# A change to a kernel

A Trainium2 kernel in raw Bass. Each change is traced through the code before it is run; then its result is given, and at the end why.

## The inputs

From the reference program:

~~~python
kernel_name = 'mk_early_fusion_d1_tok_img512_r4_7e329e'
~~~

The reference program's inputs, by name, type and shape:

~~~text
x: float32 [8, 1, 128, 128]
txt: float32 [8, 128, 128]
L0_tok_W1_w: float32 [128, 256]
L0_tok_W1_b: float32 [128]
L0_tok_W1_sw: float32 [128, 256]
L0_tok_W1_sb: float32 [128]
L0_tok_W2_w: float32 [128, 256]
L0_tok_W2_b: float32 [128]
L0_tok_W2_sw: float32 [128, 256]
L0_tok_W2_sb: float32 [128]
L0_tok_W3_w: float32 [128, 128]
L0_tok_W3_b: float32 [128]
L0_tok_eps_in1: float32 [256]
L0_tok_eps_out1: float32 [128]
L0_tok_eps_in2: float32 [256]
L0_tok_eps_out2: float32 [128]
L0_attn_Wq: float32 [128, 256]
L0_attn_bq: float32 [256]
L0_attn_Wk: float32 [128, 256]
L0_attn_bk: float32 [256]
L0_attn_Wv: float32 [128, 128]
L0_attn_bv: float32 [128]
L0_ffn_gate_w: float32 [8, 128]
L0_ffn_w1: float32 [8, 512, 128]
L0_ffn_w2: float32 [8, 128, 512]
L0_ffn_w3: float32 [8, 512, 128]
L0_ffn_sw1: float32 [512, 128]
L0_ffn_sw2: float32 [128, 512]
~~~

## The kernel

This version passes the check below. Parts that the changes do not touch are left out, as marked.

~~~python
import math
import numpy as np
import concourse.bass as bass
from concourse import mybir
from contextlib import ExitStack
B, IMG_SIDE, PATCH = 8, 128, 16
SIDE = IMG_SIDE // PATCH
N_IMG, N_TXT = SIDE * SIDE, 128
SEQ = N_IMG + N_TXT
D = 128
T = B * SEQ // 128
PAIRS = B // 2
TJ = 3
PT = TJ * 128
HEADS, DH = 8, 16
HS = 2 * HEADS
HSC = 8
LAM = 0.5
KC = PATCH * PATCH // 128
E, I = 8, 512
IC = I // 128
SLOT_TILES = (B * SEQ + E * 127) // 128
EPS = 1e-5
NPART = 3
Q_PARTS = (0, 1, 2, 0, 1, 0)
K_PARTS = (2, 1, 0, 1, 0, 0)
Q_COPIES = ((48, 0, 32), (80, 0, 16))
K_COPIES = ((48, 16, 32), (80, 32, 16))
SROWS = 16 * len(K_PARTS)
SHALF = SEQ - 128
# ... lines 31 to 35 left out
T_EARLY = 6
NO_TOKEN = 4096.0
# ... lines 38 to 44 stand in the diff
        out[name] = slice(at, at + n)
        at += n
    return out, at
def build_kernel(nc, xT, txt, wn, npack, rows, wpack, cpack, w13, w2, out):
    F32, BF16 = mybir.dt.float32, mybir.dt.bfloat16
    I32, U32 = mybir.dt.int32, mybir.dt.uint32
    ALU, ACT, AX = mybir.AluOpType, mybir.ActivationFunctionType, mybir.AxisListType
# ... lines 52 to 56 left out
    ctx = ExitStack()
    with ctx:
        def sb(name, shape, dt=F32):
# ... lines 60 to 66 stand in the diff
        words = stacks[:, :].bitcast(F32)
        free_q = words[:, 4 * SF:5 * SF]
# ... lines 69 to 79 left out
        def W(name):
            return wp_sb[:, WC[name]]
        def C(name):
            return c_sb[:, CC[name]]
        def N(name):
            return np_sb[:, NC_[name]]
        ident = C("ident")
# ... lines 87 to 89 left out
        wq_s = sb("wq_s", [128, 2 * D])
        hv = sb("hv", [128, T])
        wt = free_k[:, 2048:2304].rearrange("p (c n) -> p c n", c=KC)
        w1n = free_k[:, 2304:2560].rearrange("p (c n) -> p c n", c=KC)
# ... lines 94 to 99 stand in the diff
        gm = free_q[:, 1024:1536]
        ex = free_q[:, 1536:2048]
        mu = free_q[:, 2048:2560]
        mr = free_q[:, 2560:3072]
        h = sb("h", [128, T, D])
        hn = sb("hn", [128, T, XW])
        hnT = sb("hnT", [128, T * 128])
        stats = sb("stats", [128, T, 6])
        mv = sb("mv", [128, T, 2])
# ... lines 109 to 112 left out
        NF = 4
        NW = 3
        f_ring = sb("f_ring", [128, NF, PT])
        r1, r1v = sb("r1", [128, PT]), sb("r1v", [128, PT])
        parts = sb("parts", [128, NF, NPART, PT], BF16)
# ... lines 118 to 120 left out
        q_st, k_st = [[stacks[:, (2 * i + m) * 2 * SF:(2 * i + m + 1) * 2 * SF].rearrange("p (g t) -> p g t", g=HS) for i in range(NST)] for m in range(2)]
        vaug = sb("vaug", [128, T, HEADS, 32])
        smax = sb("smax", [128, 2, TJ, HS])
        mx_r = sb("mx_r", [128, TJ, HSC])
        mx_s = sb("mx_s", [128, 2, TJ, NPART, HSC], BF16)
# ... lines 126 to 131 stand in the diff
        o2 = sb("o2", [128, TJ * D])
        lg = sb("lg", [128, T, E])
# ... lines 134 to 161 left out
        def carve(where, *shape):
            space, at = spaces[where]
# ... lines 164 to 177 left out
        assert spaces["stack"][1] <= 2 * SF and spaces["exp"][1] <= 2 * GH * 2 * SEQ
        ld_x, ld_xr, ld_wn, ld_rows, ld_wp, ld_c, ld_id, ld_np = [sem(f"ld_{n}") for n in ("x", "xr", "wn", "rows", "wp", "c", "id", "np")]
# ... lines 180 to 192 stand in the diff
        hn_ready, hn_act = sem("hn_ready"), sem("hn_act")
        lnb_done = sem("lnb_done")
# ... lines 195 to 201 stand in the diff
        split_done = [sem(f"split_done{i}") for i in range(NF)]
# ... lines 203 to 209 stand in the diff
            i = 2 * (p - 2) + ch - 1
            return (late_max[i], 16) if i >= 0 else (max_ld[p % NST][ch], 16)
        ones_done = sem("ones_done")
        v_done = sem("v_done")
        s_ready, s_max = sem("s_ready"), sem("s_max")
# ... lines 215 to 229 left out
        INIT = 3
        CASTS = 3
# ... lines 232 to 239 stand in the diff
            outs = [("out", p - 1, j) for j in range(TJ)] if p >= 1 else []
            between = [("max", p + 1, 0)] if p + 1 < PAIRS else []
# ... lines 242 to 246 left out
        misc_no = {item: n for n, item in enumerate(misc_order)}
# ... lines 248 to 256 left out
        def mbank(item):
# ... lines 258 to 265 stand in the diff
        ORDER = (0, 2, 1)
        def batches(j):
            return {0: [(0, 128, 0)], 1: [(0, SHALF, 0), (SHALF, 128 - SHALF, 1)], 2: [(0, 128, 1)]}[j]
# ... lines 269 to 283 stand in the diff
            h_txt = h[:, :, :].rearrange("p (a j) d -> p a j d", j=TJ)
# ... lines 285 to 296 left out
            def ones_rows(b):
# ... lines 298 to 316 stand in the diff
                    sp.wait_ge(st_ready, TJ * HEADS * (p - NST + 1))
                for m, st, order in ((0, q_st[b], Q_PARTS), (1, k_st[b], K_PARTS)):
                    r = 4 * p + 2 * ch + m
# ... lines 320 to 326 stand in the diff
                                     parts[:, r % NF, part, :]).then_inc(part_ld[b][ch], 16)
            def copy_blocks(p, ch):
                b = p % NST
                sp.wait_ge(part_ld[b][ch], 16 * 2 * NPART * (p // NST + 1))
# ... lines 331 to 357 stand in the diff
                sp.wait_ge(mx_evac, 2 * p + ch + 1)
                if p >= NST:
                    sp.wait_ge(st_ready, TJ * HEADS * (p - NST + 1))
                sp.dma_start(q_st[p % NST][SROWS:SROWS + NPART, HSC * ch:HSC * (ch + 1), :].rearrange("p g t -> p (g t)"), mx_p[:, ch, :])\
                    .then_inc(max_ld[p % NST][ch], 16)
# ... lines 363 to 398 left out
        def _(pool):
            steps = [0]
            def link(ins):
                steps[0] += 1
                ins.then_inc(pool_step, 1)
                pool.wait_ge(pool_step, steps[0])
            pool.memset(vaug[:, :, :, DH + 1:32], 0.0).then_inc(init_done, 1)
            pool.memset(vaug[:, :, :, DH:DH + 1], 1.0).then_inc(init_done, 1)
            pool.memset(one8[:, :], 1.0).then_inc(init_done, 1)
# ... lines 408 to 422 stand in the diff
            for dst, name in ((ident_b, "ident"), (ones_b, "ones"), (tri_b, "tri")):
                if name == "tri":
                    pool.wait_ge(ld_c, 16)
                pool.tensor_copy(dst[:, :], C(name)).then_inc(cast_done, 1)
# ... lines 427 to 430 left out
            link(pool.tensor_scalar(hnj[:, :, 0, D], hnj[:, :, 0, D], 1.0, float(N_IMG), ALU.mult, ALU.add))
            link(pool.tensor_scalar(hnj[0:N_IMG, :, 1, D], hnj[0:N_IMG, :, 1, D], 1.0, -float(N_TXT), ALU.mult, ALU.add))
# ... lines 433 to 446 stand in the diff
                if p >= NST:
                    pool.wait_ge(st_ready, TJ * HEADS * (p - NST + 1))
# ... lines 449 to 486 left out
        def _(act):
# ... lines 488 to 501 stand in the diff
                    act.activation(hn[:, t, 0:D], h[:, t, :], ACT.Identity, bias=ln_b[:, t:t + 1], scale=rstd[:, t:t + 1]).then_inc(hn_act, 1)
            def copy_hnT(n):
                if n >= PAIRS:
                    act.wait_ge(misc_ready, misc_no[("hnT", 0, n - PAIRS)] + 1)
# ... lines 506 to 508 left out
                src = mbank(("hnT", 0, n - PAIRS)) if n >= PAIRS else bank[(5, 4)[n % 2]]
                act.activation(hnT[:, c:c + PT], src[:, 0:PT], ACT.Copy).then_inc(hnT_done, 1)
            def copy_hnT0_txt():
                act.wait_ge(tr_done, 1)
                act.activation(hnT[:, 0:PT].rearrange("p (j t) -> p j t", j=TJ)[:, 0:TJ:2, :], bank[7][:, 0:256].rearrange("p (j t) -> p j t", j=2), ACT.Copy)\
                    .then_inc(hnT_done, 1)
            def copy_hnT0_img():
                act.wait_ge(tr_done, 2)
# ... lines 517 to 528 stand in the diff
                act.wait_ge(misc_ready, misc_no[item] + 1)
                act.wait_ge(split_done[r % NF], r // NF)
                act.activation(f_ring[:, r % NF, :], mbank(item)[:, 0:PT], ACT.Identity, bias=bias_of(n)).then_inc(f_done, 1)
            def evac_max(p, ch):
                item = ("max", p, ch)
                act.wait_ge(misc_ready, misc_no[item] + 1)
# ... lines 535 to 550 left out
            def evac_av(half, bb):
# ... lines 552 to 554 left out
                act.activation(oT[:, half % 2, :, SEQ * bb:SEQ * (bb + 1)],
                               bank[4 + bb][:, 0:2 * SEQ].rearrange("p (s q) -> p s q", s=2), ACT.Copy).then_inc(av_free[bb], 1)
            exp_gate(0)
            act.wait_ge(ld_wp, 16)
            act.activation(wq_s[:, :], W("wq"), ACT.Copy, scale=DH ** -0.5).then_inc(wq_done, 1)
            exp_gate(1)
# ... lines 561 to 581 stand in the diff
            copy_hnT(3)
# ... lines 583 to 633 left out
        def _(dve):
            steps = [0]
            def link(ins):
                steps[0] += 1
                ins.then_inc(dve_step, 1)
                dve.wait_ge(dve_step, steps[0])
            def step(ins):
                steps[0] += 1
                ins.then_inc(dve_step, 1)
                return steps[0]
# ... lines 644 to 661 left out
            hj = h[:, :, :].rearrange("p (a j) d -> p a j d", j=TJ)
            def ln_stats(ts):
                for t in ts:
                    ins = dve.bn_stats(stats[:, t, :], h[:, t, :])
                link(ins)
                for t in ts:
                    ins = dve.bn_aggr(mv[:, t, :], stats[:, t, :])
                link(ins)
            def ln_rstd(sl):
                link(dve.tensor_scalar(ve[:, sl], mv[:, sl, 1], EPS, None, ALU.add))
                rsqrt(rstd[:, sl], ve[:, sl], ln_u[:, sl])
            def ln_bias(sl):
                dve.scalar_tensor_tensor(ln_b[:, sl], mv[:, sl, 0], -1.0, rstd[:, sl], ALU.mult, ALU.mult).then_inc(lnb_done, 1)
            def ln_apply(ts):
                for t in ts:
                    dve.tensor_scalar(hn[:, t, 0:D], h[:, t, :], mv[:, t, 0:1], rstd[:, t:t + 1], ALU.subtract, ALU.mult)\
                        .then_inc(hn_ready, 1)
            def norm_steps(sl):
                n = step(dve.tensor_scalar(ve[:, sl], mv[:, sl, 1], EPS, None, ALU.add))
                yield
                dve.wait_ge(dve_step, n)
                for ins in rsqrt_steps(rstd[:, sl], ve[:, sl], ln_u[:, sl]):
                    n = step(ins)
                    yield
                    dve.wait_ge(dve_step, n)
# ... lines 687 to 692 stand in the diff
            def noisy_weights(m, wdst, beside=iter(())):
                for kc in range(KC):
# ... lines 695 to 697 left out
                dve.wait_ge(dve_step, n)
# ... lines 699 to 706 left out
            def mish(i, beside=iter(())):
                c = GROUPS[i]
                dve.wait_ge(ex_done, i + 1)
                n = step(dve.scalar_tensor_tensor(mu[:, c], ex[:, c], 2.0, ex[:, c], ALU.add, ALU.mult))
                next(beside, None)
                dve.wait_ge(dve_step, n)
                n = step(dve.tensor_scalar(mr[:, c], mu[:, c], MISH_TOP, 2.0, ALU.min, ALU.add))
                next(beside, None)
                dve.wait_ge(dve_step, n)
                n = step(dve.reciprocal(ex[:, c], mr[:, c]))
                dve.wait_ge(inner_done, i + 1)
                m = step(dve.scalar_tensor_tensor(inner[:, c], tok_bank(i, 0), bn_[:, 0:1], inner[:, c], ALU.add, ALU.mult))
                dve.wait_ge(dve_step, n)
                n = step(dve.scalar_tensor_tensor(mu[:, c], mu[:, c], MISH_TOP, ex[:, c], ALU.min, ALU.mult))
                next(beside, None)
                dve.wait_ge(dve_step, n)
                dve.tensor_tensor(g_sb[:, c], mu[:, c], inner[:, c], ALU.mult).then_inc(act_done, 1)
                next(beside, None)
            def image_tokens(i):
# ... lines 726 to 750 stand in the diff
                dve.wait_ge(s_ready, g + 1)
                if p >= 2 and g % (TJ * HEADS) == 0:
                    dve.wait_ge(mx_split, 2 * (p - 1))
                dve.tensor_reduce(smax[:, p % 2, j, 2 * hd:2 * hd + 2], bank[g % 2][:, 0:2 * SEQ].rearrange("p (s k) -> p s k", s=2),
                                  AX.X, ALU.max, negate=True).then_inc(s_max, 1)
            def split_steps(p, ch):
# ... lines 757 to 761 left out
                src = smax[:, p % 2, :, HSC * ch:HSC * (ch + 1)]
# ... lines 763 to 773 left out
            def out_tile(p, n):
                item = ("out", p, n)
# ... lines 776 to 792 left out
            def choose(i):
# ... lines 794 to 796 left out
                def wide(ap):
                    return ap.rearrange("p (t a) -> p t a", a=1).to_broadcast([128, n, E])
# ... lines 799 to 826 left out
            n = step(dve.tensor_tensor(peb[:, :], C("pe"), rows_sb[:, 0, :], ALU.add))
# ... lines 828 to 834 stand in the diff
                n = step(dve.bn_aggr(mv[:, 1, :], stats[:, 1, :]))
                yield
                dve.wait_ge(dve_step, n)
                yield from norm_steps(slice(1, 2))
            TEXT = (3, 5) + LN_TEXT
            def text_steps():
# ... lines 841 to 851 left out
                dve.wait_ge(dve_step, n)
            text = text_steps()
            for _ in image_norm():
                next(text, None)
            ln_apply((1,))
# ... lines 857 to 878 stand in the diff
                dve.wait_ge(dve_step, n)
                for t in LN_LAST:
                    n = step(dve.bn_aggr(mv[:, t, :], stats[:, t, :]))
                yield
                dve.wait_ge(dve_step, n)
                n = step(dve.tensor_scalar(ve[:, sl], mv[:, sl, 1], EPS, None, ALU.add))
                yield
                dve.wait_ge(dve_step, n)
                for ins in rsqrt_steps(rstd[:, sl], ve[:, sl], ln_u[:, sl]):
                    n = step(ins)
# ... lines 889 to 904 stand in the diff
                        for i in range(TJ):
                            row_max(p + 1, hd, i)
# ... lines 907 to 910 left out
                        if hd % 4 == 3:
                            splitting = split_steps(p + 1, hd // 4)
# ... lines 913 to 1010 left out
            add_base(SLOT_TILES - 1)
# ... lines 1012 to 1017 stand in the diff
            ins.then_inc(eo_mm, 1)
            def gates(i, m):
# ... lines 1020 to 1027 stand in the diff
            def image_tokens(i):
# ... lines 1029 to 1035 stand in the diff
                if n == 1:
                    pe.wait_ge(hn_ready, 2 * TJ)
                    pe.wait_ge(hnT_done, 2)
                elif n < PAIRS:
                    pe.wait_ge(hn_act, len(LN_TEXT) + n - 1)
                else:
                    pe.wait_ge(hn_ready, TJ * (n - PAIRS + 3))
                if n == 3:
                    pe.wait_ge(hnT_done, copies(n - 2))
                if n >= PAIRS:
                    wait_bank(("hnT", 0, n - PAIRS))
                dst = mbank(("hnT", 0, n - PAIRS)) if n >= PAIRS else bank[(5, 4)[n % 2]]
                for i in range(TJ):
                    ins = pe.transpose(dst[:, 128 * i:128 * (i + 1)], hn[:, TJ * (n % PAIRS) + i, 0:D], ident)
                ins.then_inc(misc_ready if n >= PAIRS else tr_done, 1)
# ... lines 1051 to 1055 left out
            def transposes0_img():
                pe.wait_ge(hn_ready, 3)
# ... lines 1058 to 1079 stand in the diff
                item = ("proj", p, n)
                wait_bank(item)
                if n < 4:
                    pe.matmul(mbank(item)[:, 0:PT], weight_of(n), hnT[:, tok], start=True, stop=True).then_inc(misc_ready, 1)
                    return
# ... lines 1085 to 1103 stand in the diff
                                        q_st[p % NST][0:SROWS, 2 * hd + s, 128 * j + r0:128 * j + r0 + rn],
                                        k_st[p % NST][0:SROWS, 2 * hd + s, SEQ * bb:SEQ * (bb + 1)], start=True, stop=True)
                ins.then_inc(s_ready, 1)
            def max_rows(p, ch):
                item = ("max", p, ch)
# ... lines 1109 to 1114 left out
                ins.then_inc(misc_ready, 1)
            def score_t(p, hd, i):
                g = TJ * (HEADS * p + hd) + i
                j = ORDER[i]
# ... lines 1119 to 1126 stand in the diff
                    for r0, rn, bb in batches(j):
                        ins = pe.matmul(bank[2 + g % 2][r0:r0 + rn, SEQ * s:SEQ * (s + 1)],
# ... lines 1129 to 1131 left out
            def weigh(half, u):
# ... lines 1133 to 1140 left out
                for a in range(4):
                    for bb in ((u,) if u < 2 else (0, 1)):
                        j, r0, rn = (2 * u, 0, 128) if u < 2 else (1, SHALF * bb, SHALF)
# ... lines 1144 to 1146 left out
            def out_rows(p, n):
# ... lines 1148 to 1150 left out
                item = ("out", p, n)
# ... lines 1152 to 1179 left out
            def ranks(i):
# ... lines 1181 to 1184 left out
                last = c1 // E - 1
# ... lines 1186 to 1213 left out
            gates(0, 1)
            gates(1, 0)
# ... lines 1216 to 1245 stand in the diff
                    half = 2 * p + hd // 4
                    for i in range(TJ):
# ... lines 1248 to 1265 left out
                    last = p == PAIRS - 1
# ... lines 1267 to 1347 left out
            for t in range(SLOT_TILES):
# ... lines 1349 to 1353 left out
                last = t + 1 == SLOT_TILES
# ... lines 1355 to 1364 left out
def layouts(inputs):
# ... lines 1366 to 1368 left out
    x = a["x"].reshape(B, SIDE, PATCH, SIDE, PATCH).transpose(2, 4, 0, 1, 3).reshape(KC, 128, B * N_IMG).transpose(1, 0, 2)
# ... lines 1370 to 1379 stand in the diff
             sw2=g("ffn_sw2").T.reshape(IC, 128, D).transpose(1, 0, 2).reshape(128, IC * D), gate=g("ffn_gate_w").T)
# ... lines 1381 to 1405 left out
~~~

## The check

Each version is built for the chip and then run in the instruction-level simulator with its race detector on. The run must end, and the outputs must be finite and agree with the reference within bounds. A version can fail by a data race, a semaphore race, a deadlock, NaN or inf, wrong values, a read of memory that it has not written, or a refusal by the build. The simulator fills memory that was never written with NaN and refuses most reads of bytes that still belong to an earlier tile. The race detector takes semaphore waits and drains, with what follows from them, as order. Queue order serves between TensorE's matmuls and transposes, except in the row-tile case below; on another engine it does not order a compute instruction's write after an earlier compute instruction's read, whatever the distance. It also counts as data races, when nothing orders them, two engines on one PSUM bank and 32-partition quadrant, reads included; two matmuls from different row tiles of one tiling mode into one bank and quadrant; and two Pool instructions in which different Q7 cores both read or both write the same 16 partitions, the cores being counted from each operand's start partition. A wait on an engine's compute instruction covers its earlier compute instructions. Most reads of SBUF or PSUM bytes last written under another tensor's name are refused, padding included.

## Change 1, to the kernel above

~~~diff
--- before.py
+++ after.py
@@ -38,7 +38,7 @@
 GROUPS = (slice(0, 2 * N_IMG), slice(2 * N_IMG, 4 * N_IMG), slice(4 * N_IMG, B * N_IMG))
 LN_FIRST, LN_TEXT, LN_LAST = (3, 4, 5), (6, 8, 9, 11), (7, 10)
 MISH_TOP = (math.exp(20.0) + 2.0) * math.exp(20.0)
-N_COLS = dict(ei1=KC, ei2=KC, eo1=1, eo2=1, b1=1, sb1=1, b2=1, sb2=1, bq=2, bk=2)
+N_COLS = dict(ei1=KC, ei2=KC, eo1=1, eo2=1, b1=1, sb1=1, b2=1, sb2=1, bq=2, bk=2, bqw=HS // 4, bkw=HS // 4)
 def columns(cols):
     at, out = 0, {}
     for name, n in cols.items():
@@ -60,7 +60,8 @@
             return ctx.enter_context(nc.sbuf_tensor(name, shape, dt))
         def sem(name):
             return ctx.enter_context(nc.semaphore(name))
-        bank = [ctx.enter_context(nc.psum_tensor(f"bank{i}", [128, 512], F32)) for i in range(8)]
+        s_banks = ctx.enter_context(nc.psum_tensor("s_banks", [128, 4, 512], F32))
+        bank = [s_banks[:, i, :] for i in range(4)] + [ctx.enter_context(nc.psum_tensor(f"bank{i}", [128, 512], F32)) for i in range(4, 8)]
         NST = 3
         SF = HS * PT // 2
         stacks = sb("stacks", [128, 2 * NST * 2 * SF], BF16)
@@ -94,6 +95,7 @@
         w2n = free_k[:, 2560:2816].rearrange("p (c n) -> p c n", c=KC)
         bn_ = sb("bn_", [128, 2])
         bq4 = sb("bq4", [128, 2])
+        bqw4 = sb("bqw4", [128, HS // 4])
         peb = sb("peb", [128, 128])
         g_sb = free_q[:, 0:512]
         inner = free_q[:, 512:1024]
@@ -126,6 +128,7 @@
         mx_p = sb("mx_p", [NPART * HSC, 2, PT], BF16)
         GH = TJ * HEADS // 2
         p_ring = sb("p_ring", [128, 2, GH, 2, SEQ])
+        qk_wide = p_ring[:, 0, :, :, :].rearrange("p g s q -> p (g s q)")[:, 0:2 * (HS // 4) * PT].rearrange("p (m u t) -> p m u t", m=2, u=HS // 4)
         oT = sb("oT", [128, 2, 2, PT])
         rs = sb("rs", [128, TJ, HS])
         o1 = sb("o1", [128, TJ, HS, DH])
@@ -180,13 +183,13 @@
         ld_txt = [sem("ld_txt0"), sem("ld_txt1")]
         cast_done = sem("cast_done")
         wq_done = sem("wq_done")
-        hi0_done, r1_done, mid0_done, mid1_done = [sem(n) for n in ("hi0_done", "r1_done", "mid0_done", "mid1_done")]
+        wide_done, rest_done, hi_act, mid_act = [sem(n) for n in ("wide_done", "rest_done", "hi_act", "mid_act")]
         w_ld, w_cp = sem("w_ld"), sem("w_cp")
         dve_step, pool_step = sem("dve_step"), sem("pool_step")
         diag_done, eo_mm = sem("diag_done"), sem("eo_mm")
         noisy = sem("noisy")
         tok_mm = sem("tok_mm")
-        inner_done = sem("inner_done")
+        inner_done, mr_done, rec_done = sem("inner_done"), sem("mr_done"), sem("rec_done")
         ex_done = sem("ex_done")
         act_done = sem("act_done")
         h_mm = sem("h_mm")
@@ -195,7 +198,7 @@
         tr_done = sem("tr_done")
         hnT_done = sem("hnT_done")
         bq_done = sem("bq_done")
-        misc_ready, misc0_ready = sem("misc_ready"), sem("misc0_ready")
+        misc_ready = sem("misc_ready")
         out_read = sem("out_read")
         f_done = sem("f_done")
         hi_done, mid_done = sem("hi_done"), sem("mid_done")
@@ -203,7 +206,6 @@
         part_ld = [[sem(f"part_ld{i}{c}") for c in range(2)] for i in range(NST)]
         stack_ld = [[sem(f"stack_ld{i}{c}") for c in range(2)] for i in range(NST)]
         max_ld = [[sem(f"max_ld{i}{c}") for c in range(2)] for i in range(NST)]
-        quarter_ld = sem("quarter_ld")
         init_done = sem("init_done")
         late_max = [sem(f"late_max{i}") for i in range(3)]
         def max_loaded(p, ch):
@@ -232,8 +234,9 @@
         STACK_DMAS = len(Q_COPIES) + len(K_COPIES)
         def proj_items(p):
             return [("proj", p, n) for n in range(5)]
-        PROJ0_BANKS = (6, 7, 0, 1)
-        misc_order = [("proj", 0, 4)] + proj_items(1) + [("max", 0, 0)]
+        WIDE = [("wide", u, m) for u in range(HS // 4) for m in range(2)]
+        ROWS0 = [("proj", 0, n) for n in range(5)]
+        misc_order = WIDE[0:2] + ROWS0[0:1] + WIDE[2:4] + ROWS0[1:4] + WIDE[4:6] + ROWS0[4:5] + proj_items(1)[0:2] + WIDE[6:8] + proj_items(1)[2:5] + [("max", 0, 0)]
         for p in range(PAIRS):
             ahead = proj_items(p + 2) if p + 2 < PAIRS else []
             misc_order += ahead[0:2] + [("max", p, 1)] + ahead[2:5]
@@ -258,8 +261,10 @@
             return bank[6 + misc_no[item] % 2]
         def evacuated(item):
             kind, p, n = item
+            if kind == "wide":
+                return wide_done, 2 * p + n + 1
             if kind == "proj":
-                return (f_done, 4 * (p - 1) + n + 1) if n < 4 else (v_done, p + 1)
+                return (f_done, 4 * p + n + 1) if n < 4 else (v_done, p + 1)
             if kind == "hnT":
                 return hnT_done, copies(PAIRS + n)
             return (mx_evac, 2 * p + n + 1) if kind == "max" else (out_read, TJ * p + n + 1)
@@ -269,15 +274,17 @@
         def copies(n):
             return n + 2
         def tok_bank(i, m):
-            at = GROUPS[i].start - (GROUPS[1].start if i else 0)
-            return bank[2 * (i > 0) + m][:, at:at + GROUPS[i].stop - GROUPS[i].start]
-        def part0(eng, m, part):
-            st, order = ((q_st[0], Q_PARTS), (k_st[0], K_PARTS))[m]
-            j = order.index(part)
-            eng.dma_start(st[16 * j:16 * (j + 1), 0:HSC, :].rearrange("p g t -> p (g t)"), parts[:, m, part, :]).then_inc(part_ld[0][0], 16)
-        def copy_quarter(eng, st, to, at, n, first):
-            g = slice(0, HSC // 2) if first else slice(HSC // 2, HSC)
-            eng.dma_start(st[to:to + n, g, :], st[at:at + n, g, :]).then_inc(quarter_ld if first else stack_ld[0][0], 16)
+            if i == 2:
+                return bank[5][:, 256 * m:256 * (m + 1)]
+            return bank[2 * i + m][:, 0:128]
+        ACT_SPLITS = 8
+        def hi_of(r):
+            return (hi_act, r + 1) if r < ACT_SPLITS else (hi_done, r - ACT_SPLITS + 1)
+        def mid_of(r):
+            return (mid_act, r + 1) if r < ACT_SPLITS else (mid_done, r - ACT_SPLITS + 1)
+        def pair0_tile(g):
+            u, i = divmod(g, 2 * TJ)
+            return u, 2 * u + i % 2, i // 2
         block = ctx.enter_context(nc.Block())
         @block.sync
         def _(sp):
@@ -298,19 +305,6 @@
                 v = k_st[b][SROWS:SROWS + NPART, :, :].rearrange("p g t -> p (g t)").rearrange("p (a c) -> p a c", c=128)
                 o = ones_b[SROWS:SROWS + NPART, :].rearrange("p (a c) -> p a c", a=1).to_broadcast([NPART, HS * PT // 128, 128])
                 sp.dma_start(v, o).then_inc(ones_done, 16)
-            def gather_pair0():
-                for m in range(2):
-                    sp.wait_ge(hi0_done, m + 1)
-                    part0(sp, m, 0)
-                for m in range(2):
-                    sp.wait_ge(mid0_done, m + 1)
-                    part0(sp, m, 1)
-                sp.wait_ge(split_done[0], 1)
-                part0(sp, 0, 2)
-            def copies_q0(first):
-                sp.wait_ge(part_ld[0][0], 16 * 2 * NPART)
-                for to, at, n in Q_COPIES:
-                    copy_quarter(sp, q_st[0], to, at, n, first)
             def gather_parts(p, ch):
                 b = p % NST
                 if p >= NST:
@@ -320,7 +314,7 @@
                     for part in range(NPART):
                         j = order.index(part)
                         if part < 2:
-                            sp.wait_ge((hi_done, mid_done)[part], r - 3)
+                            sp.wait_ge(*(hi_of, mid_of)[part](r))
                         else:
                             sp.wait_ge(split_done[r % NF], r // NF + 1)
                         sp.dma_start(st[16 * j:16 * (j + 1), HSC * ch:HSC * (ch + 1), :].rearrange("p g t -> p (g t)"),
@@ -331,27 +325,12 @@
                 for st, copies in ((q_st[b], Q_COPIES), (k_st[b], K_COPIES)):
                     for to, at, n in copies:
                         sp.dma_start(st[to:to + n, HSC * ch:HSC * (ch + 1), :], st[at:at + n, HSC * ch:HSC * (ch + 1), :]).then_inc(stack_ld[b][ch], 16)
-            def gather_second(part, m):
-                if part < 2:
-                    sp.wait_ge((hi0_done, mid1_done)[part], (3, 1)[part] + m)
-                else:
-                    sp.wait_ge(split_done[2 + m], 1)
-                st, order = ((q_st[0], Q_PARTS), (k_st[0], K_PARTS))[m]
-                j = order.index(part)
-                sp.dma_start(st[16 * j:16 * (j + 1), HSC:HS, :].rearrange("p g t -> p (g t)"), parts[:, 2 + m, part, :]).then_inc(part_ld[0][1], 16)
             sp.wait_ge(cast_done, CASTS)
             ones_rows(0)
             ones_rows(1)
-            gather_pair0()
-            gather_second(0, 0)
-            gather_second(0, 1)
-            gather_second(1, 0)
-            copies_q0(True)
-            copies_q0(False)
-            gather_second(1, 1)
-            gather_second(2, 0)
-            gather_second(2, 1)
-            copy_blocks(0, 1)
+            for ch in range(2):
+                gather_parts(0, ch)
+                copy_blocks(0, ch)
             sp.wait_ge(h_mm, 3)
             ones_rows(2)
             def load_max(p, ch):
@@ -408,15 +387,22 @@
             link(pool.memset(empty[:, :], 0.0))
             pool.memset(empty[:, D:XW], NO_TOKEN).then_inc(zero_done, 1)
             pool.wait_ge(zero_done, 1)
+            def rest(r):
+                pool.wait_ge(hi_act, r + 1)
+                pool.tensor_tensor(f_ring[:, r % NF, :], f_ring[:, r % NF, :], parts[:, r % NF, 0, :], ALU.subtract).then_inc(rest_done, 1)
+            def low(r):
+                pool.wait_ge(rest_done, r + 1)
+                pool.wait_ge(mid_act, r + 1)
+                pool.tensor_tensor(parts[:, r % NF, 2, :], f_ring[:, r % NF, :], parts[:, r % NF, 1, :], ALU.subtract).then_inc(split_done[r % NF], 1)
             def split(r):
-                pool.wait_ge(f_done, r - 3)
+                pool.wait_ge(f_done, r + 1)
                 pool.wait_ge(part_ld[(r // 4 - 1) % NST][r % 4 // 2], 16 * 2 * NPART * ((r // 4 - 1) // NST + 1))
                 f, pr = f_ring[:, r % NF, :], parts[:, r % NF, :, :]
                 pool.tensor_scalar(pr[:, 0, :], f, 1.0, 0.0, ALU.mult, ALU.add).then_inc(hi_done, 1)
-                pool.wait_ge(hi_done, r - 3)
+                pool.wait_ge(hi_done, r - ACT_SPLITS + 1)
                 link(pool.tensor_tensor(r1[:, :], f, pr[:, 0, :], ALU.subtract))
                 pool.tensor_scalar(pr[:, 1, :], r1[:, :], 1.0, 0.0, ALU.mult, ALU.add).then_inc(mid_done, 1)
-                pool.wait_ge(mid_done, r - 3)
+                pool.wait_ge(mid_done, r - ACT_SPLITS + 1)
                 pool.tensor_tensor(pr[:, 2, :], r1[:, :], pr[:, 1, :], ALU.subtract).then_inc(split_done[r % NF], 1)
                 pool.wait_ge(split_done[r % NF], r // NF + 1)
             pool.wait_ge(ld_id, 16)
@@ -433,14 +419,30 @@
             link(pool.tensor_scalar(vals[:, :, 1], C("token"), C("token")[:, 0:1], None, ALU.subtract))
             link(pool.tensor_tensor(vals[:, :, 0], C("token"), vals[:, :, 1], ALU.subtract))
             pool.tensor_scalar(vals[:, :, 0], vals[:, :, 0], 1.0, 1.0, ALU.mult, ALU.add).then_inc(ids_done, 1)
-            for r in (2, 3):
-                f, pr = f_ring[:, r, :], parts[:, r, :, :]
-                pool.wait_ge(r1_done, r + 1)
-                pool.tensor_scalar(pr[:, 1, :], f, 1.0, 0.0, ALU.mult, ALU.add).then_inc(mid1_done, 1)
-                pool.wait_ge(mid1_done, r - 1)
-                pool.tensor_tensor(pr[:, 2, :], f, pr[:, 1, :], ALU.subtract).then_inc(split_done[r], 1)
-                pool.wait_ge(split_done[r], 1)
-            for r in range(4, 4 * PAIRS):
+            last = GROUPS[2]
+            for r in range(2):
+                rest(r)
+            low(0)
+            pool.wait_ge(ex_done, 3)
+            link(pool.tensor_scalar(gm[:, last], ex[:, last], 1.0, 2.0, ALU.mult, ALU.add))
+            link(pool.tensor_tensor(mu[:, last], gm[:, last], ex[:, last], ALU.mult))
+            link(pool.tensor_scalar(mu[:, last], mu[:, last], MISH_TOP, 0.0, ALU.min, ALU.add))
+            pool.tensor_scalar(mr[:, last], mu[:, last], 1.0, 2.0, ALU.mult, ALU.add).then_inc(mr_done, 1)
+            for r in range(2, 4):
+                rest(r)
+                low(r - 1)
+            low(3)
+            pool.wait_ge(rec_done, 1)
+            link(pool.tensor_tensor(mu[:, last], mu[:, last], ex[:, last], ALU.mult))
+            pool.tensor_tensor(g_sb[:, last], mu[:, last], inner[:, last], ALU.mult).then_inc(act_done, 1)
+            pool.wait_ge(act_done, 3)
+            rest(4)
+            for r in range(5, ACT_SPLITS):
+                rest(r)
+                low(r - 1)
+            low(ACT_SPLITS - 1)
+            pool.wait_ge(split_done[(ACT_SPLITS - 1) % NF], 2)
+            for r in range(ACT_SPLITS, 4 * PAIRS):
                 split(r)
             def load_late_max(p, ch):
                 pool.wait_ge(mx_evac, 2 * p + ch + 1)
@@ -488,14 +490,10 @@
             act.dma_start(x_sb[:, :, GROUPS[0]], xT[:, :, GROUPS[0]]).then_inc(ld_x, 16)
             def exp_gate(i):
                 c = GROUPS[i]
-                act.wait_ge(tok_mm, 2 * i + 1)
+                act.wait_ge(tok_mm, 2 * i + 1 + (i == 2))
                 act.activation(ex[:, c], tok_bank(i, 0), ACT.Exp, bias=bn_[:, 0:1]).then_inc(ex_done, 1)
                 act.wait_ge(tok_mm, 2 * i + 2)
                 act.activation(inner[:, c], tok_bank(i, 1), ACT.Identity, bias=bn_[:, 1:2]).then_inc(inner_done, 1)
-            def copies_k0(first):
-                act.wait_ge(part_ld[0][0], 16 * 2 * NPART)
-                for to, at, n in K_COPIES:
-                    copy_quarter(act, k_st[0], to, at, n, first)
             def normalise(ts, k):
                 act.wait_ge(lnb_done, k)
                 for t in ts:
@@ -517,12 +515,18 @@
                 act.activation(hnT[:, 128:256], bank[4][:, 128:256], ACT.Copy).then_inc(hnT_done, 1)
             def bias_of(n):
                 return N("bk")[:, n // 2:n // 2 + 1] if n % 2 else bq4[:, n // 2:n // 2 + 1]
-            def hi0(n):
-                act.wait_ge(misc0_ready, n + 1)
-                act.activation(parts[:, n, 0, :], bank[PROJ0_BANKS[n]][:, 0:PT], ACT.Identity, bias=bias_of(n)).then_inc(hi0_done, 1)
-            def mid0(n):
-                act.wait_ge(r1_done, n + 1)
-                act.activation(parts[:, n, 1, :], f_ring[:, n, :], ACT.Copy).then_inc(mid0_done, 1)
+            def evac_wide(u, m):
+                act.wait_ge(misc_ready, misc_no[("wide", u, m)] + 1)
+                bias = N("bkw")[:, u:u + 1] if m else bqw4[:, u:u + 1]
+                act.activation(qk_wide[:, m, u, :], mbank(("wide", u, m))[:, 0:PT], ACT.Identity, bias=bias).then_inc(wide_done, 1)
+            def hi(r):
+                act.wait_ge(f_done, r + 1)
+                if r >= NF:
+                    act.wait_ge(part_ld[0][r % 4 // 2], 16 * 2 * NPART)
+                act.activation(parts[:, r % NF, 0, :], f_ring[:, r % NF, :], ACT.Copy).then_inc(hi_act, 1)
+            def mid(r):
+                act.wait_ge(rest_done, r + 1)
+                act.activation(parts[:, r % NF, 1, :], f_ring[:, r % NF, :], ACT.Copy).then_inc(mid_act, 1)
             def evac_proj(p, n):
                 r = 4 * p + n
                 item = ("proj", p, n)
@@ -561,21 +565,36 @@
             copy_hnT0_txt()
             copy_hnT0_img()
             act.wait_ge(bq_done, 1)
-            hi0(0)
-            hi0(1)
-            mid0(0)
-            mid0(1)
-            hi0(2)
-            hi0(3)
-            act.wait_ge(split_done[1], 1)
-            part0(act, 1, 2)
+            def f_hi(r):
+                evac_proj(r // 4, r % 4)
+                hi(r)
+            evac_wide(0, 0)
+            evac_wide(0, 1)
+            f_hi(0)
+            evac_wide(1, 0)
+            evac_wide(1, 1)
+            f_hi(1)
+            mid(0)
             exp_gate(2)
-            copies_k0(True)
-            copies_k0(False)
+            f_hi(2)
+            mid(1)
+            f_hi(3)
+            mid(2)
+            evac_wide(2, 0)
+            mid(3)
+            evac_wide(2, 1)
             copy_hnT(1)
+            f_hi(4)
+            f_hi(5)
+            mid(4)
+            evac_wide(3, 0)
+            mid(5)
+            evac_wide(3, 1)
+            f_hi(6)
+            f_hi(7)
+            mid(6)
+            mid(7)
             normalise(LN_TEXT, 1)
-            for n in range(4):
-                evac_proj(1, n)
             evac_max(0, 0)
             normalise(LN_LAST, 2)
             copy_hnT(2)
@@ -687,6 +706,7 @@
             for m, (bb, ss) in enumerate((("b1", "sb1"), ("b2", "sb2"))):
                 ins = dve.scalar_tensor_tensor(bn_[:, m:m + 1], N(ss), noise[:, 4 + m:5 + m], N(bb), ALU.mult, ALU.add)
             ins.then_inc(noisy, 1)
+            dve.tensor_scalar(bqw4[:, :], N("bqw"), DH ** -0.5, None, ALU.mult)
             dve.tensor_scalar(bq4[:, :], N("bq"), DH ** -0.5, None, ALU.mult).then_inc(bq_done, 1)
             dve.wait_ge(ld_wn, 16)
             dve.wait_ge(eo_mm, 1)
@@ -726,25 +746,20 @@
                 a0, n = ((0, 1), (1, 1), (2, PAIRS - 2))[i]
                 dve.wait_ge(h_mm, i + 1)
                 pb = peb[:, :].rearrange("p (a d) -> p a d", a=1).to_broadcast([128, n, D])
-                src = bank[4] if i == 0 else bank[5]
-                at = D * (i == 2)
-                link(dve.tensor_tensor(hj[:, a0:a0 + n, 1, :], src[:, at:at + n * D].rearrange("p (a d) -> p a d", a=n), pb, ALU.add))
-            def bias_of(n):
-                return N("bk")[:, n // 2:n // 2 + 1] if n % 2 else bq4[:, n // 2:n // 2 + 1]
-            def rest0(n):
-                dve.wait_ge(hi0_done, n + 1)
-                dve.scalar_tensor_tensor(f_ring[:, n, :], bank[PROJ0_BANKS[n]][:, 0:PT], bias_of(n), parts[:, n, 0, :], ALU.add, ALU.subtract)\
-                    .then_inc(r1_done, 1)
-            def low0(n):
-                dve.wait_ge(mid0_done, n + 1)
-                dve.wait_ge(r1_done, n + 1)
-                dve.tensor_tensor(parts[:, n, 2, :], f_ring[:, n, :], parts[:, n, 1, :], ALU.subtract).then_inc(split_done[n], 1)
+                src = bank[5] if i == 2 else bank[4]
+                at = D * (2 * i if i < 2 else 1)
+                return step(dve.tensor_tensor(hj[:, a0:a0 + n, 1, :], src[:, at:at + n * D].rearrange("p (a d) -> p a d", a=n), pb, ALU.add))
             def take_v(p):
                 item = ("proj", p, 4)
                 dve.wait_ge(misc_ready, misc_no[item] + 1)
                 bv = rows_sb[:, 1:2, :].rearrange("p a (h d) -> p a h d", d=DH).to_broadcast([128, TJ, HEADS, DH])
                 dve.tensor_tensor(vaug[:, TJ * p:TJ * (p + 1), :, 0:DH], mbank(item)[:, 0:PT].rearrange("p (j h d) -> p j h d", j=TJ, d=DH),
                                   bv, ALU.add).then_inc(v_done, 1)
+            def row_max0(g):
+                u, hd, i = pair0_tile(g)
+                dve.wait_ge(s_ready, g + 1)
+                a = 2 * (g % 2)
+                dve.tensor_reduce(smax[:, 0, ORDER[i], 2 * hd:2 * hd + 2], s_banks[:, a:a + 2, 0:SEQ], AX.X, ALU.max, negate=True).then_inc(s_max, 1)
             def row_max(p, hd, i):
                 g = TJ * (HEADS * p + hd) + i
                 j = ORDER[i]
@@ -828,7 +843,9 @@
             next(norm_txt, None)
             dve.wait_ge(dve_step, n)
             def image_norm():
-                yield image_tokens(0)
+                n = image_tokens(0)
+                yield
+                dve.wait_ge(dve_step, n)
                 n = step(dve.bn_stats(stats[:, 1, :], h[:, 1, :]))
                 yield
                 dve.wait_ge(dve_step, n)
@@ -857,22 +874,33 @@
             mish(1, text)
             for _ in text:
                 pass
-            rest0(0)
-            rest0(1)
-            low0(0)
-            low0(1)
-            rest0(2)
-            rest0(3)
-            image_tokens(1)
-            ln_stats((4,))
-            ln_rstd(slice(TJ, T))
-            ln_apply(LN_FIRST)
-            ln_bias(slice(TJ, T))
-            take_v(0)
-            mish(2)
+            def pair1_norm():
+                n = image_tokens(1)
+                yield
+                dve.wait_ge(dve_step, n)
+                n = step(dve.bn_stats(stats[:, 4, :], h[:, 4, :]))
+                yield
+                dve.wait_ge(dve_step, n)
+                n = step(dve.bn_aggr(mv[:, 4, :], stats[:, 4, :]))
+                yield
+                dve.wait_ge(dve_step, n)
+                yield from norm_steps(slice(TJ, T))
+                for t in LN_FIRST:
+                    yield ln_apply((t,))
+                yield ln_bias(slice(TJ, T))
+            def last_factor():
+                c = GROUPS[2]
+                dve.wait_ge(inner_done, 3)
+                n = step(dve.scalar_tensor_tensor(inner[:, c], tok_bank(2, 0), bn_[:, 0:1], inner[:, c], ALU.add, ALU.mult))
+                yield
+                dve.wait_ge(dve_step, n)
+                dve.wait_ge(mr_done, 1)
+                yield dve.reciprocal(ex[:, c], mr[:, c]).then_inc(rec_done, 1)
             def last_norm_steps():
                 sl = slice(7, 11, 3)
-                yield image_tokens(2)
+                n = image_tokens(2)
+                yield
+                dve.wait_ge(dve_step, n)
                 for t in LN_LAST:
                     n = step(dve.bn_stats(stats[:, t, :], h[:, t, :]))
                 yield
@@ -889,16 +917,24 @@
                     yield
                     dve.wait_ge(dve_step, n)
                 yield ln_bias(sl)
-            splitting, last_norm = iter(()), last_norm_steps()
+            splitting, pair1, last_mish, last_norm = iter(()), pair1_norm(), last_factor(), last_norm_steps()
             for a in range(TJ * HEADS):
-                if a == GH - 2:
+                row_max0(a)
+                for _ in range(3):
+                    next(pair1, None)
+                if a in (4, 7):
+                    next(last_mish)
+                if a == 9:
+                    take_v(0)
+                if a == GH + 7:
                     take_v(1)
-                row_max(0, a // TJ, a % TJ)
                 next(splitting, None)
-                for _ in range((a >= 3) + (a >= GH + 4)):
+                for _ in range((a >= GH + 2) + (a >= GH + 3)):
                     next(last_norm, None)
                 if (a + 1) % GH == 0:
                     splitting = split_steps(0, a // GH)
+            for _ in last_norm:
+                pass
             for p in range(PAIRS):
                 for hd in range(HEADS):
                     if p + 1 < PAIRS:
@@ -1012,6 +1048,8 @@
         @block.tensor
         def _(pe):
             pe.wait_ge(ld_id, 16)
+            for b in (6, 7):
+                pe.matmul(bank[b][:, 256:PT], ident, ident, start=True, stop=True)
             pe.wait_ge(diag_done, 2)
             for m in range(2):
                 ins = pe.matmul(bank[6][:, 128 * m:128 * (m + 1)], C("ones"), diag[:, m, :], start=True, stop=True)
@@ -1020,8 +1058,6 @@
                 c = GROUPS[i]
                 pe.wait_ge(ld_xr if i else ld_x, 16)
                 pe.wait_ge(noisy, m + 2)
-                if i == 2:
-                    pe.wait_ge(act_done, 2)
                 for kc in range(KC):
                     ins = pe.matmul(tok_bank(i, m), (w1n, w2n)[m][:, kc, :], x_sb[:, kc, c], start=(kc == 0), stop=(kc == KC - 1))
                 ins.then_inc(tok_mm, 1)
@@ -1029,7 +1065,7 @@
                 pe.wait_ge(act_done, i + 1)
                 pe.wait_ge(ld_wp, 16)
                 for a in ((0,), (1,), range(2, PAIRS))[i]:
-                    dst = bank[5][:, D * (a - 1):D * a] if i else bank[4][:, 0:D]
+                    dst = bank[5][:, D * (a - 1):D * a] if i == 2 else bank[4][:, 2 * D * a:2 * D * a + D]
                     ins = pe.matmul(dst, g_sb[:, 128 * a:128 * (a + 1)], W("w3"), start=True, stop=True)
                 ins.then_inc(h_mm, 1)
             def transposes(n):
@@ -1058,22 +1094,25 @@
                 pe.transpose(bank[4][:, 128:256], hn[:, 1, 0:D], ident).then_inc(tr_done, 1)
             def weight_of(n):
                 return (W("wk") if n % 2 else wq_s)[:, 128 * (n // 2):128 * (n // 2) + 128]
-            def proj0(n, img):
-                pe.wait_ge(hnT_done, 2 if img else 1)
+            def wide(u, m, tiles=range(TJ)):
+                item = ("wide", u, m)
+                if tiles[0] == 0:
+                    wait_bank(item)
+                pe.wait_ge(hnT_done, 2 if 1 in tiles else 1)
                 pe.wait_ge(wq_done, 1)
-                if n >= 2:
-                    pe.wait_ge(act_done, 1)
-                tok = [bank[PROJ0_BANKS[n]][:, 0:PT].rearrange("p (j t) -> p j t", j=TJ), hnT[:, 0:PT].rearrange("p (j t) -> p j t", j=TJ)]
-                dst, src = [v[:, 1, :] if img else v[:, 0:TJ:2, :] for v in tok]
-                ins = pe.matmul(dst, weight_of(n), src, start=True, stop=True)
-                if img:
-                    ins.then_inc(misc0_ready, 1)
+                w = (W("wk") if m else wq_s[:, :]).rearrange("p (c d g) -> p c d g", c=2, d=DH)
+                dst = mbank(item)[:, 0:PT].rearrange("p (j t) -> p j t", j=TJ)
+                src = hnT[:, 0:PT].rearrange("p (j t) -> p j t", j=TJ)
+                t = slice(tiles[0], tiles[-1] + 1, tiles[-1] - tiles[0] if len(tiles) == 2 else 1)
+                for a in range(4):
+                    slot = 4 * u + a
+                    ins = pe.matmul(dst[32 * a:32 * a + DH, t, :], w[:, slot // HSC, :, slot % HSC], src[:, t, :], start=True, stop=True)
+                if 1 in tiles:
+                    ins.then_inc(misc_ready, 1)
             def wait_bank(item):
                 n = misc_no[item]
                 if n >= 2:
                     pe.wait_ge(*evacuated(misc_order[n - 2]))
-                else:
-                    pe.wait_ge(r1_done, n + 1)
             def proj(p, n):
                 tok = slice(PT * p, PT * (p + 1))
                 pe.wait_ge(hnT_done, copies(p))
@@ -1085,19 +1124,29 @@
                 for j in range(TJ):
                     ins = pe.matmul(mbank(item)[:, 128 * j:128 * (j + 1)], hnT[:, PT * p + 128 * j:PT * p + 128 * (j + 1)], W("wv"), start=True, stop=True)
                 ins.then_inc(misc_ready, 1)
+            def score0(g):
+                u, hd, i = pair0_tile(g)
+                j = ORDER[i]
+                if g < 2:
+                    pe.wait_ge(act_done, g + 1)
+                else:
+                    pe.wait_ge(s_max, g - 1)
+                pe.wait_ge(wide_done, 2 * u + 2)
+                for s in range(2):
+                    a = 32 * (2 * (g % 2) + s)
+                    for r0, rn, bb in batches(j):
+                        ins = pe.matmul(bank[2 * (g % 2) + s][r0:r0 + rn, 0:SEQ], qk_wide[a:a + DH, 0, u, 128 * j + r0:128 * j + r0 + rn],
+                                        qk_wide[a:a + DH, 1, u, SEQ * bb:SEQ * (bb + 1)], start=True, stop=True, tile_position=(a, r0))
+                ins.then_inc(s_ready, 1)
+            def stacked(p, ch):
+                pe.wait_ge(part_ld[p % NST][ch], 16 * 2 * NPART * (p // NST + 1))
+                pe.wait_ge(stack_ld[p % NST][ch], 16 * STACK_DMAS * (p // NST + 1))
             def score(p, hd, i):
                 g = TJ * (HEADS * p + hd) + i
                 j = ORDER[i]
-                if g < 2:
-                    pe.wait_ge(r1_done, 3 + g)
-                if g == 0:
-                    pe.wait_ge(part_ld[0][0], 16 * 2 * NPART)
-                    pe.wait_ge(quarter_ld, 16 * STACK_DMAS)
-                elif g % GH == 0 or g == GH // 2:
-                    pe.wait_ge(part_ld[p % NST][hd // 4], 16 * 2 * NPART * (p // NST + 1))
-                    pe.wait_ge(stack_ld[p % NST][hd // 4], 16 * STACK_DMAS * (p // NST + 1))
-                if g >= 2:
-                    pe.wait_ge(s_max, g - 1)
+                if g % GH == 0:
+                    stacked(p, hd // 4)
+                pe.wait_ge(s_max, g - 1)
                 for s in range(2):
                     for r0, rn, bb in batches(j):
                         ins = pe.matmul(bank[g % 2][r0:r0 + rn, SEQ * s:SEQ * (s + 1)],
@@ -1119,8 +1168,10 @@
                 if g % GH == 0:
                     pe.wait_ge(*max_loaded(p, hd // 4))
                     pe.wait_ge(ones_done, 16 * NST)
+                if p == 0 and g % GH == 0:
+                    stacked(0, hd // 4)
                 if g == 0:
-                    pe.wait_ge(act_done, 3)
+                    pe.wait_ge(s_max, TJ * HEADS)
                 if g >= 2:
                     pe.wait_ge(exp_done, g - 1)
                 for s in range(2):
@@ -1216,30 +1267,41 @@
             gates(1, 1)
             image_tokens(0)
             transposes0_txt()
-            proj0(0, False)
+            wide(0, 0, (0, 2))
             transposes0_img()
-            proj0(1, False)
-            proj0(0, True)
-            proj0(1, True)
-            for img in (False, True):
-                for n in (2, 3):
-                    proj0(n, img)
-            gates(2, 0)
-            gates(2, 1)
-            proj(0, 4)
+            wide(0, 1, (0, 2))
+            wide(0, 0, (1,))
+            wide(0, 1, (1,))
             image_tokens(1)
-            transposes(1)
-            proj(1, 0)
+            proj(0, 0)
             for g in range(TJ * HEADS):
-                if g in (1, 3, 5, 8):
-                    proj(1, (1, 3, 5, 8).index(g) + 1)
-                if g == 4:
+                score0(g)
+                if g < 2:
+                    wide(1, g)
+                if g == 2:
+                    proj(0, 1)
+                if g == 3:
+                    gates(2, 0)
+                    gates(2, 1)
+                if g in (4, 5):
+                    proj(0, g - 2)
+                if g in (6, 7):
+                    wide(2, g - 6)
+                if g == 8:
+                    proj(0, 4)
+                if g == 9:
+                    transposes(1)
+                if g in (10, 11):
+                    proj(1, g - 10)
+                if g in (12, 13):
+                    wide(3, g - 12)
+                if g == 13:
                     image_tokens(2)
+                if g in (14, 15, 16):
+                    proj(1, g - 12)
                 if g == GH + 5:
                     max_rows(0, 0)
-                if g == TJ * HEADS - 1:
-                    transposes(2)
-                score(0, g // TJ, g % TJ)
+            transposes(2)
             transposes(3)
             for p in range(PAIRS):
                 for hd in range(HEADS):
@@ -1370,10 +1432,12 @@
     wn = np.stack([g("tok_" + n).T.reshape(KC, 128, 128).transpose(1, 0, 2) for n in ("W1_w", "W1_sw", "W2_w", "W2_sw")], axis=1)
     def heads(w):
         return w.reshape(-1, 2, HSC, DH).transpose(0, 1, 3, 2).reshape(-1, 2 * D)
+    def wide(v):
+        return np.concatenate([v.reshape(HS // 4, 4, DH), np.zeros((HS // 4, 4, 32 - DH), f32)], axis=2).reshape(HS // 4, 128).T
     col = lambda v: v.reshape(-1, 128).T
     n = dict(ei1=col(g("tok_eps_in1")), ei2=col(g("tok_eps_in2")), eo1=col(g("tok_eps_out1")), eo2=col(g("tok_eps_out2")),
              b1=col(g("tok_W1_b")), sb1=col(g("tok_W1_sb")), b2=col(g("tok_W2_b")), sb2=col(g("tok_W2_sb")),
-             bq=col(heads(g("attn_bq"))), bk=col(heads(g("attn_bk"))))
+             bq=col(heads(g("attn_bq"))), bk=col(heads(g("attn_bk"))), bqw=wide(g("attn_bq")), bkw=wide(g("attn_bk")))
     npack = np.concatenate([n[k] for k in N_COLS], axis=1)
     rows = np.stack([g("tok_W3_b"), g("attn_bv")])[None]
     w = dict(wq=heads(g("attn_Wq")), wk=heads(g("attn_Wk")), wv=g("attn_Wv"), w3=g("tok_W3_w").T, sw1=g("ffn_sw1").T,
~~~

### Trace

1. Hunks in order.
- `N_COLS`, `layouts`: new columns `bqw`, `bkw`; tile `bqw4`.
- Banks 0-3 become one tensor `s_banks`.
- `qk_wide` aliases `p_ring[:, 0]`.
- Semaphores: `wide_done, rest_done, hi_act, mid_act, mr_done, rec_done` in; `hi0_done, r1_done, mid0_done, mid1_done, misc0_ready, quarter_ld` out.
- `misc_order` gains eight wide items and proj(0,0..3); `f_done` counts from 4p.
- `tok_bank(2)` moves to bank 5.
- SP: pair 0 uses `gather_parts`, `copy_blocks`.
- Pool: `rest`, `low`, mish of group 2.
- ACT: `evac_wide`, `hi`, `mid`, new order.
- DVE: `row_max0`, `pair1_norm`, `last_factor`; image tile 1 in bank 4.
- PE: identity matmuls, `wide`, `score0`, `stacked`, new order.

2. Does `evac_wide` read unwritten PSUM? It reads `[:, 0:PT]`, 128 partitions by 384 columns, while `wide` writes only `dst[32 * a:32 * a + DH]`. Columns 256:384 of banks 6 and 7 come from the new `pe.matmul(bank[b][:, 256:PT], ident, ident)`. Bank 6 columns 0:256 come from the `diag` matmuls. Bank 7 columns 0:256 are what `copy_hnT0_txt` reads; their writer is left out, but PE calls `transposes0_txt()` before any `wide`. The Trainium skill, "PSUM — Partial Sum Buffer", says a starting matmul clears bits, not data, so the gap partitions hold finite old values. `score0` reads only `a:a + DH`.

3. Space and values. `p_ring[:, 0]` holds 12·2·192 = 4608 floats; `qk_wide` takes 2·4·384 = 3072. `heads` orders columns (c, d, g), and `w[:, slot // 8, :, slot % 8]` picks slot c·8+g; `wide(v)` puts slot 4u+a at partitions 32a.. of column u. `pair0_tile`: g=0 gives u0, hd0; g=7 gives u1, hd3, i0, a=64+32s, slots 6,7 = 2hd+s; g=23 gives hd7, i2. g 0..11 cover heads 0..3, as `split_steps(0, 0)` needs. `bqw4` is written just before the instruction that raises `bq_done`, which ACT awaits; that wait covers it. The exp lines that overwrite `p_ring` are left out.

4. Row tiles. In `score0` bank `2*(g%2)+s` always pairs with row tile `32*(2*(g%2)+s)`: one row tile per bank. `tile_position=(a, r0)` equals the operands' start partition and the output's, as "TensorE: Matmul & The Clock Gate" in the Trainium skill requires, with 0/32/64/96 allowed. `wide` uses four column tiles on separate quadrants of one bank, which is permitted.

5. Banks 0-3. g=0 waits `act_done` 1, g=1 waits 2; mish(i) waited `ex_done` and `inner_done`, so both ACT and DVE reads of `tok_bank(i, *)` are behind. g≥2 waits `s_max` g−1, the reduce of g−2 on the same bank pair. Handover: `score` g=24 writes bank 0 after `s_max` 23 (reduce 22, banks 0,1); `score_t` g=0 writes bank 2 after `s_max` 24 (reduce 23, banks 2,3). The removed `act_done` 3 wait guarded group 2 in banks 2,3, which has moved away.

6. Bank 4. PE `image_tokens(1)` writes 256:384; could it collide with `copy_hnT0_img`? `wide(0, 0, (1,))` precedes it with `hnT_done` 2. DVE reads at D·2 = 256 after `h_mm` 2. `transposes(1)` waits `hn_ready` 6, raised by `ln_apply` downstream of that read.

7. Bank 5. No printed line uses it before `gates(2, *)`, so dropping `act_done` 2 exposes nothing there. `exp_gate(2)` waits `tok_mm` 6, after both gates. `last_factor` reads after `inner_done` 3, behind both ACT reads. PE `image_tokens(2)` writes 128:384 after `act_done` 3, which Pool raises after `rec_done`, itself after the DVE read. `transposes(2)` waits `hn_act` 5, tile 7, reached through `lnb_done` 2 after the DVE read of those tokens.

8. Mish on Pool. gm = ex+2, mu = min(gm·ex, TOP), mr = mu+2, ex = 1/mr, g = mu·ex·inner: the same formula. All operands are SBUF. The reciprocal overwrites `ex` after `mr_done`, which covers Pool's reads; Pool rewrites `mu` after `rec_done`. The three `act_done` increments are chained DVE, DVE, Pool through `rec_done`.

9. Misc order against PE order. List: W00 W01 P00 W10 W11 P01 P02 P03 W20 W21 P04 P10 P11 W30 W31 P12 P13 P14 max. PE: W00, W01, P00, then g0, g1, g2, g4, g5, g6, g7, g8, g10, g11, g12, g13, g14-16, g17. Identical. `wide_done` is 2u+m+1 in ACT's order; `score0` needs 2, 4, 6, 8 at g=0, 6, 12, 18, issued by g=−, 1, 7, 13. W00 into bank 6 follows `gates`, which waited `noisy`; W01 into bank 7 waits `hnT_done` 1.

10. Split ring. `evac_proj` r waits `split_done[r%4]` r//4; `low(r−4)` waited `rest_done` and `mid_act`, so all reads of `f_ring` are behind. `hi(4)` waits `part_ld[0][0]` 96 (six DMAs), `hi(6)` waits `part_ld[0][1]`; `mid` and `low` inherit that. `rest` overwrites `f_ring` after `hi_act`. `split(8)`: `f_done` 9, `part_ld[1][0]` 96, `hi_done` 1, matching `hi_of(8)`; r=15 gives 8. `stack_ld[0][ch]` reaches 64 through `copy_blocks`, awaited by `stacked` in `score_t` at g=0, 12.

11. A cycle? Pool waits `ex_done` 3: ACT passes `mid(0)` (rest 0 done), PE reaches g=3 on `s_max` 2. DVE a=4 needs `inner_done` 3, a=7 `mr_done`: both available. `low(3)` needs `mid(3)`, after W20 at g=6. `transposes(1)` at g=9 blocks PE until `hn_ready` 6; DVE has 30 steps through a=9 and needs 7 plus the length of `rsqrt_steps`, which is left out. `mid(4)` needs `rest(4)`, after `rec_done`, free of PE beyond g=7. P11 needs `v_done` 1, raised at a=9. `last_norm` begins at a=14, with `h_mm` 3 from g=13. `max_rows` at g=17 now follows `score0(17)`, giving `splitting` six steps, one more than before; its waits are left out.

12. DVE neighbours. `last_norm` rewrites `mv`, `ve`, `rstd` for tiles 7, 10 after `ln_bias(slice(TJ, T))` read them; the wait on its first `step` covers that earlier read, provided `pair1` ends within 45 steps. `lnb_done` keeps its order 1, 2.

13. Weighing. No printed line gives an unordered access, an unmet wait or an unwritten read. The riskiest new access is `evac_wide` across the gap partitions, closed by the identity matmuls into `bank[b][:, 256:PT]`; next is the bank 4 write, closed by `hnT_done` 2. The residual risks are a build refusal of the strided 16-column weights or the output at partition 96, and waits in left-out lines. The version should pass.

Verdict before the run: it passes the check (chance of passing: 72 in 100).

### Result

The version passed the check.

## Why change 1 passed

A near version read memory that it had not written, or went out of bounds:

~~~text
RuntimeError: Attempt to read data for psum tensor bank6 (id: 4) accessed memory that's partially uninitialized
~~~

From that version to this one:

~~~diff
--- before.py
+++ after.py
@@ -1049,4 +1049,6 @@
         def _(pe):
             pe.wait_ge(ld_id, 16)
+            for b in (6, 7):
+                pe.matmul(bank[b][:, 256:PT], ident, ident, start=True, stop=True)
             pe.wait_ge(diag_done, 2)
             for m in range(2):
~~~

The weak place was `evac_wide`. It reads `mbank(("wide", u, m))[:, 0:PT]`, all 128 partitions by 384 columns, while `wide` writes only `dst[32 * a:32 * a + DH]`, 16 partitions of each quadrant. The other 64 partitions need an earlier writer under the same tensor name.

In bank 6 the two `diag` matmuls fill columns 0:256. The first wide item, `("wide", 0, 0)`, has `misc_no` 0 and lands in bank 6, before any full-height `proj`. For columns 256:384 of the gap partitions, the only printed earlier writer is the new `pe.matmul(bank[b][:, 256:PT], ident, ident, start=True, stop=True)`. TensorE queue order places it before `wide`, and `evac_wide` waits on `misc_ready`.

The near version lacks these two lines and stopped with "bank6 (id: 4) accessed memory that's partially uninitialized". The message names no instruction; the reader is likely `evac_wide(0, 0)`. The rule comes from the check and the message: most reads that cover unwritten bytes are refused, even if the values go unused. The Trainium skill, "PSUM — Partial Sum Buffer", states that a starting matmul clears bits, not data, so the identity values survive the start of `wide`. `score0` reads only `a:a + DH`, so the gap values likely never reach a result on the chip (not run).

The trace in hindsight. Step 2 decided it: it set the 128-partition read against the 16-partition writes and closed columns 256:384 with the identity matmuls, the lines the near version lacks.

Step 12 is false in one detail: "`mv`, `ve`, `rstd` … after `ln_bias(slice(TJ, T))` read them". `ln_bias` reads `mv` and `rstd` only; its conclusion stands. In step 11, "free of PE beyond g=7" holds for `rec_done` alone: `rest(4)` also waits `hi_act` 5, and `hi(4)` follows `proj(1, 0)`, which PE issues at g=10. No printed line makes that a cycle.

Left-out lines carried step 2 (writer of bank 7, columns 0:256), step 3 (exp writes to `p_ring`), step 9 (readers of bank 6 behind `noisy`), and steps 11 and 12 (length of `rsqrt_steps`, waits of `max_rows`). The pass settles these for the simulator, and shows that the build accepts the strided weights and the output at partition 96.

To carry over. When a change has matmuls write only part of the partitions of a PSUM bank and one instruction evacuates all 128, find for the first use of each bank an earlier writer of the gap partitions over every column read.
